# Max-block pipeline of the attention heads: deeper run-ahead, a new PSUM bank rotation around the max transpose, and an earlier hand-over of the max rows

A Trainium2 kernel in raw Bass, reviewed for correctness before it was run.

## The reference

~~~python
import numpy as np
import jax
import jax.numpy as jnp
def _softmax(x, axis=-1):
    return jax.nn.softmax(x, axis=axis)
def _gelu(x):
    return jax.nn.gelu(x, approximate=True)
def _silu(x):
    return jax.nn.silu(x)
def _sigmoid(x):
    return jax.nn.sigmoid(x)
def _layernorm(x, axis=-1, eps=1e-05):
    m = jnp.mean(x, axis=axis, keepdims=True)
    v = jnp.var(x, axis=axis, keepdims=True)
    return (x - m) / jnp.sqrt(v + eps)
def _scatter_add(tgt, idx, src, axis=0):
    return tgt.at[idx].add(src)
def _segment_sum(src, seg, n):
    return jax.ops.segment_sum(src, seg, n)
kernel_name = 'mk_xattn_ffn_d1_seqx_r8_882644'
def setup_inputs(seed: int=0):
    np.random.seed(seed)
    _w = jnp.asarray
    def _rec_inputs():
        import jax
        import jax.numpy as jnp
        _rk = jax.random.key(seed)
        x = -0.0003929 + 0.9999 * jax.random.normal(jax.random.fold_in(_rk, 1), (1, 1024, 128), jnp.float32)
        _lenS = 1024 - jax.random.randint(jax.random.fold_in(_rk, 7), (1,), 0, max(1, 1024 // 4) + 1, jnp.int32)
        _lenS2 = 6404 - jax.random.randint(jax.random.fold_in(_rk, 8), (1,), 0, max(1, 6404 // 4) + 1, jnp.int32)
        _ctx_768P = jax.random.normal(jax.random.fold_in(_rk, 11), (1, 16, 96), jnp.float32)
        _ctx_768c = jax.random.dirichlet(jax.random.fold_in(_rk, 511), 0.3 * jnp.ones((16,), jnp.float32), (1, 6404))
        _ctx_768t = jnp.einsum('bsk,bkd->bsd', _ctx_768c, _ctx_768P)
        _ctx_768t = _ctx_768t * jax.lax.rsqrt(jnp.mean(jnp.square(_ctx_768t)) + 1e-12) * 0.953939
        ctx_768 = -0.000630117 + 0.999904 * (_ctx_768t + 0.3 * jax.random.normal(jax.random.fold_in(_rk, 611), (1, 6404, 96), jnp.float32))
        return (x, ctx_768)
    x, ctx_768 = _rec_inputs()
    def _L0_xattn_setup():
        import jax, jax.numpy as jnp
        import numpy as np
        NUM_HEAD = 16
        LN_EPS = 1e-05
        def _layernorm(x, g, b):
            m = jnp.mean(x, axis=-1, keepdims=True)
            v = jnp.var(x, axis=-1, keepdims=True)
            return (x - m) * jax.lax.rsqrt(v + LN_EPS) * g + b
        B, T, N, D, L = (32, 64, 77, 128, 96)
        ks = jax.random.split(jax.random.key(seed), 6)
        s = 0.02
        return {'x': jax.random.normal(ks[0], (B, T, D), jnp.float32), 'xf': jax.random.normal(ks[1], (B, N, L), jnp.float32), 'q_w': jax.random.normal(ks[2], (D, D), jnp.float32) * s, 'q_b': jnp.zeros((D,), jnp.float32), 'k_w': jax.random.normal(ks[3], (L, D), jnp.float32) * s, 'k_b': jnp.zeros((D,), jnp.float32), 'v_w': jax.random.normal(ks[4], (L, D), jnp.float32) * s, 'v_b': jnp.zeros((D,), jnp.float32), 'ln_g': jnp.ones((D,), jnp.float32), 'ln_b': jnp.zeros((D,), jnp.float32), 'tln_g': jnp.ones((L,), jnp.float32), 'tln_b': jnp.zeros((L,), jnp.float32)}
    _L0_xattn_all = _L0_xattn_setup()
    _L0_xattn_in = {k: v for k, v in _L0_xattn_all.items() if k in ('q_w', 'q_b', 'k_w', 'k_b', 'v_w', 'v_b', 'ln_g', 'ln_b', 'tln_g', 'tln_b')}
    del _L0_xattn_all
    def _L0_ffn_setup():
        import jax, jax.numpy as jnp
        import numpy as np
        B, S, D, F, E, R, K = (1, 64, 128, 512, 8, 16, 2)
        SCALING = 32.0 / 16.0
        EPS = 1e-06
        def _forward(x, norm_w, w1, w3, w2, gate_w, a1, b1, a3, b3, a2, b2):
            Bq, Sq, Dq = x.shape
            nx = x * jax.lax.rsqrt(jnp.mean(x * x, axis=-1, keepdims=True) + EPS) * norm_w
            t = nx.reshape(-1, Dq)
            probs = jax.nn.softmax(t @ gate_w.T, axis=-1)
            topw, topi = jax.lax.top_k(probs, K)
            topw = topw / jnp.sum(topw, axis=-1, keepdims=True)
            weights = jnp.sum(jax.nn.one_hot(topi, E, dtype=t.dtype) * topw[..., None], axis=1)
            base1 = t @ w1.T
            base3 = t @ w3.T
            h1 = base1[None] + SCALING * jnp.einsum('etr,efr->etf', jnp.einsum('td,erd->etr', t, a1), b1)
            h3 = base3[None] + SCALING * jnp.einsum('etr,efr->etf', jnp.einsum('td,erd->etr', t, a3), b3)
            act = jax.nn.silu(h1) * h3
            out_e = jnp.einsum('etf,df->etd', act, w2) + SCALING * jnp.einsum('etr,edr->etd', jnp.einsum('etf,erf->etr', act, a2), b2)
            out = jnp.einsum('te,etd->td', weights, out_e)
            return out.reshape(Bq, Sq, Dq)
        key = jax.random.key(seed)
        ks = jax.random.split(key, 12)
        w = lambda k, shape: jax.random.normal(k, shape, dtype=jnp.float32) * 0.02
        return {'x': jax.random.normal(ks[0], (B, S, D), dtype=jnp.float32), 'norm_w': jnp.ones((D,), jnp.float32), 'w1': w(ks[1], (F, D)), 'w3': w(ks[2], (F, D)), 'w2': w(ks[3], (D, F)), 'gate_w': w(ks[4], (E, D)), 'a1': w(ks[5], (E, R, D)), 'b1': w(ks[6], (E, F, R)), 'a3': w(ks[7], (E, R, D)), 'b3': w(ks[8], (E, F, R)), 'a2': w(ks[9], (E, R, F)), 'b2': w(ks[10], (E, D, R))}
    _L0_ffn_all = _L0_ffn_setup()
    _L0_ffn_in = {k: v for k, v in _L0_ffn_all.items() if k in ('norm_w', 'w1', 'w3', 'w2', 'gate_w', 'a1', 'b1', 'a3', 'b3', 'a2', 'b2')}
    del _L0_ffn_all
    return {'x': x, 'ctx_768': ctx_768, 'L0_xattn_q_w': _L0_xattn_in['q_w'], 'L0_xattn_q_b': _L0_xattn_in['q_b'], 'L0_xattn_k_w': _L0_xattn_in['k_w'], 'L0_xattn_k_b': _L0_xattn_in['k_b'], 'L0_xattn_v_w': _L0_xattn_in['v_w'], 'L0_xattn_v_b': _L0_xattn_in['v_b'], 'L0_xattn_ln_g': _L0_xattn_in['ln_g'], 'L0_xattn_ln_b': _L0_xattn_in['ln_b'], 'L0_xattn_tln_g': _L0_xattn_in['tln_g'], 'L0_xattn_tln_b': _L0_xattn_in['tln_b'], 'L0_ffn_norm_w': _L0_ffn_in['norm_w'], 'L0_ffn_w1': _L0_ffn_in['w1'], 'L0_ffn_w3': _L0_ffn_in['w3'], 'L0_ffn_w2': _L0_ffn_in['w2'], 'L0_ffn_gate_w': _L0_ffn_in['gate_w'], 'L0_ffn_a1': _L0_ffn_in['a1'], 'L0_ffn_b1': _L0_ffn_in['b1'], 'L0_ffn_a3': _L0_ffn_in['a3'], 'L0_ffn_b3': _L0_ffn_in['b3'], 'L0_ffn_a2': _L0_ffn_in['a2'], 'L0_ffn_b2': _L0_ffn_in['b2']}
def reference(x, ctx_768, L0_xattn_q_w, L0_xattn_q_b, L0_xattn_k_w, L0_xattn_k_b, L0_xattn_v_w, L0_xattn_v_b, L0_xattn_ln_g, L0_xattn_ln_b, L0_xattn_tln_g, L0_xattn_tln_b, L0_ffn_norm_w, L0_ffn_w1, L0_ffn_w3, L0_ffn_w2, L0_ffn_gate_w, L0_ffn_a1, L0_ffn_b1, L0_ffn_a3, L0_ffn_b3, L0_ffn_a2, L0_ffn_b2):
    import jax
    import jax.numpy as jnp
    def _L0_xattn_ref(x, xf, q_w, q_b, k_w, k_b, v_w, v_b, ln_g, ln_b, tln_g, tln_b):
        import jax, jax.numpy as jnp
        import numpy as np
        NUM_HEAD = 16
        LN_EPS = 1e-05
        def _layernorm(x, g, b):
            m = jnp.mean(x, axis=-1, keepdims=True)
            v = jnp.var(x, axis=-1, keepdims=True)
            return (x - m) * jax.lax.rsqrt(v + LN_EPS) * g + b
        B, T, D = x.shape
        N = xf.shape[1]
        H = NUM_HEAD
        dh = D // H
        xn = _layernorm(x, ln_g, ln_b)
        xfn = _layernorm(xf, tln_g, tln_b)
        q = (xn @ q_w + q_b).reshape(B, T, H, dh)
        k = (xfn @ k_w + k_b).reshape(B, N, H, dh)
        v = (xfn @ v_w + v_b).reshape(B, N, H, dh)
        att = jnp.einsum('bthd,bnhd->btnh', q, k) / np.float32(np.sqrt(dh))
        w = jax.nn.softmax(att, axis=2)
        y = jnp.einsum('btnh,bnhd->bthd', w, v).reshape(B, T, D)
        return y
    def _L0_ffn_ref(x, norm_w, w1, w3, w2, gate_w, a1, b1, a3, b3, a2, b2):
        import jax, jax.numpy as jnp
        import numpy as np
        B, S, D, F, E, R, K = (1, 64, 128, 512, 8, 16, 2)
        SCALING = 32.0 / 16.0
        EPS = 1e-06
        def _forward(x, norm_w, w1, w3, w2, gate_w, a1, b1, a3, b3, a2, b2):
            Bq, Sq, Dq = x.shape
            nx = x * jax.lax.rsqrt(jnp.mean(x * x, axis=-1, keepdims=True) + EPS) * norm_w
            t = nx.reshape(-1, Dq)
            probs = jax.nn.softmax(t @ gate_w.T, axis=-1)
            topw, topi = jax.lax.top_k(probs, K)
            topw = topw / jnp.sum(topw, axis=-1, keepdims=True)
            weights = jnp.sum(jax.nn.one_hot(topi, E, dtype=t.dtype) * topw[..., None], axis=1)
            base1 = t @ w1.T
            base3 = t @ w3.T
            h1 = base1[None] + SCALING * jnp.einsum('etr,efr->etf', jnp.einsum('td,erd->etr', t, a1), b1)
            h3 = base3[None] + SCALING * jnp.einsum('etr,efr->etf', jnp.einsum('td,erd->etr', t, a3), b3)
            act = jax.nn.silu(h1) * h3
            out_e = jnp.einsum('etf,df->etd', act, w2) + SCALING * jnp.einsum('etr,edr->etd', jnp.einsum('etf,erf->etr', act, a2), b2)
            out = jnp.einsum('te,etd->td', weights, out_e)
            return out.reshape(Bq, Sq, Dq)
        return _forward(x, norm_w, w1, w3, w2, gate_w, a1, b1, a3, b3, a2, b2)
    x = x + _L0_xattn_ref(_layernorm(x, axis=-1), ctx_768, L0_xattn_q_w, L0_xattn_q_b, L0_xattn_k_w, L0_xattn_k_b, L0_xattn_v_w, L0_xattn_v_b, L0_xattn_ln_g, L0_xattn_ln_b, L0_xattn_tln_g, L0_xattn_tln_b)
    x = x + _L0_ffn_ref(_layernorm(x, axis=-1), L0_ffn_norm_w, L0_ffn_w1, L0_ffn_w3, L0_ffn_w2, L0_ffn_gate_w, L0_ffn_a1, L0_ffn_b1, L0_ffn_a3, L0_ffn_b3, L0_ffn_a2, L0_ffn_b2)
    return x
_drawn_inputs = setup_inputs
def setup_inputs(seed=0):
    import zlib
    import numpy as np
    out = dict(_drawn_inputs(seed))
    spreads = {'L0_xattn_q_b': (0.0, 0.8),
     'L0_xattn_k_b': (0.0, 0.8),
     'L0_xattn_v_b': (0.0, 0.1),
     'L0_xattn_ln_g': (1.0, 0.6),
     'L0_xattn_ln_b': (0.0, 0.8),
     'L0_xattn_tln_g': (1.0, 0.6),
     'L0_xattn_tln_b': (0.0, 0.39),
     'L0_ffn_norm_w': (1.0, 0.6)}
    factors = {'L0_xattn_q_w': 8.0,
     'L0_xattn_k_w': 8.0,
     'L0_ffn_w1': 3.978,
     'L0_ffn_w3': 3.64,
     'L0_ffn_w2': 3.641,
     'L0_ffn_gate_w': 8.0,
     'L0_ffn_a1': 8.0,
     'L0_ffn_b1': 8.0,
     'L0_ffn_a3': 8.0,
     'L0_ffn_b3': 8.0,
     'L0_ffn_a2': 8.0,
     'L0_ffn_b2': 8.0}
    for name, (base, spread) in spreads.items():
        noise = np.random.default_rng([zlib.crc32(name.encode()), seed]).standard_normal(out[name].shape)
        drawn = base * np.exp(spread * noise) if base else spread * noise
        out[name] = jnp.asarray(drawn.astype(out[name].dtype))
    for name, factor in factors.items():
        out[name] = (out[name] * factor).astype(out[name].dtype)
    return out
~~~

## The kernel before

This version passed the check below.

Parts that the change does not touch are left out, as marked.

~~~python
import numpy as np
import concourse.bass as bass
from concourse import mybir
from contextlib import ExitStack
def xattn_ffn(nc, x, ctx_in, q_w, q_b, k_w, k_b, v_w, v_b, ln_g, ln_b, tln_g, tln_b,
              norm_w, w1, w3, w2, gate_w, a1, b1, a3, b3, a2, b2, out):
    fp32 = mybir.dt.float32
    bf16 = mybir.dt.bfloat16
    ALU = mybir.AluOpType
    ACT = mybir.ActivationFunctionType
    AX = mybir.AxisListType
    T, D = x.shape[1], x.shape[2]
    NK, L = ctx_in.shape[1], ctx_in.shape[2]
    H = 16
    DH = D // H
    TA = T // 128
    NT = NK // 128
    NM = NT * 128
    NL = NK - NM
    HALF = T // 2
    F = w1.shape[0]
    FC = F // 128
    E, R = a1.shape[0], a1.shape[1]
    LN_EPS, RMS_EPS, LORA = 1e-5, 1e-6, 2.0
    QSCALE = float(1.0 / np.sqrt(np.float32(DH)))
    QROW = 32
    KR = QROW + 9 * DH
    VW = 32
    YW = DH + 1
    CT = 8
    CW = CT * 128
    NC = -(-NT // CT)
    MB = 512
    GT = MB // 128
    NB = -(-NM // MB)
    MAXB = NB * TA
    AHEAD = TA
    PR = 5
    PAIRS = NT // 2
    TERMS = [(i, j) for i in range(3) for j in range(3)][:128 // R]
    DOWN_LAG = FC + 2
    def chunk(c):
        return c * CW, min(CW, NM - c * CW)
    def group(g):
        return g * MB, min(MB, NM - g * MB)
    q_parts = nc.dram_tensor("q_parts", (H, 9 * DH, T), bf16, kind="Internal").ap()
    y_parts = nc.dram_tensor("y_parts", (2, H, YW, T), fp32, kind="Internal").ap()
    la_parts = nc.dram_tensor("la_parts", (2, 3, E * R, T), bf16, kind="Internal").ap()
    lb_parts = nc.dram_tensor("lb_parts", (2, 3, E * R, F), bf16, kind="Internal").ap()
    k_parts = nc.dram_tensor("k_parts", (H, 3 * DH, NM), bf16, kind="Internal").ap()
    ctx = ExitStack()
    with ctx:
        def sb(name, shape, dt=fp32):
            return ctx.enter_context(nc.sbuf_tensor(name, shape, dt))
        def pb(name, shape, dt=fp32):
            return ctx.enter_context(nc.psum_tensor(name, shape, dt))
        def sem(name):
            return ctx.enter_context(nc.semaphore(name))
        x_sb = sb("x_sb", [128, TA, D])
        k_op = [sb(f"k_op{i}", [128, NM], bf16) for i in range(2)]
        q_exp = [sb(f"q_exp{i}", [128, T], bf16) for i in range(2)]
        q_max = [sb(f"q_max{i}", [128, T], bf16) for i in range(2)]
        v_all = sb("v_all", [128, NT, D])
        v_head = [sb(f"v_head{i}", [128, NT, VW]) for i in range(2)]
        probs = sb("probs", [128, PR, T])
        blockmax = sb("blockmax", [128, TA, NB + 1])
        negmax = sb("negmax", [128, TA])
        mparts = sb("mparts", [128, TA, 2], bf16)
        mparts_all = sb("mparts_all", [128, H, TA, 2], bf16)
        left_scores = sb("left_scores", [128, TA, H * NL])
        left_max = sb("left_max", [128, TA, H])
        v_left = sb("v_left", [H * NL, H * YW])
        ident = sb("ident", [128, 128])
        ident_b = sb("ident_b", [128, 128], bf16)
        den_sel = sb("den_sel", [2 * H, H])
        sums = [sb(f"sums{i}", [128, HALF]) for i in range(2)]
        space1 = sb("space1", [128, 3 * E * F])
        ctx_sb = space1[:, 0:NT * L].rearrange("p (j l) -> p j l", l=L)
        kn_t = space1[0:L + 1, NT * L:NT * L + NM]
        q_t = space1[:, NT * L + NM:NT * L + NM + T]
        lb = space1[:, 0:E * F].bitcast(bf16).rearrange("p (m e f) -> p m e f", m=2, e=E)
        b_split = space1[:, E * F:E * F + 3 * F].bitcast(bf16).rearrange("p (j n) -> p j n", j=3)
        b_res = space1[:, E * F + 3 * F:E * F + 5 * F]
        w2e = space1[:, 2 * E * F:3 * E * F].rearrange("p (e f) -> p e f", e=E)
        space2 = sb("space2", [128, 7680])
        y_num = space2[:, 0:2 * T].rearrange("p (i t) -> p i t", i=2)
        y_den = space2[0:2 * H, 2 * T:3 * T]
# ... lines 88 to 97 left out
        ctx_left = sb("ctx_left", [NL, L])
        bn = sb("bn", [128, NT, 6])
        stat = sb("stat", [128, 4, NT])
        bnl = sb("bnl", [NL, 6])
        statl = sb("statl", [NL, 4])
# ... lines 103 to 116 left out
        QB, LNG, LNB, TLG, TLB, NW = range(6)
# ... lines 118 to 148 left out
        SC = pb("SC", [128, 2, T])
        MX = pb("MX", [128, 3, MB])
        AC = pb("AC", [128, HALF])
        SCB = SC[:, :, :].rearrange("p a (b c) -> p (a b) c", c=MB)
# ... lines 153 to 161 left out
        S = {n: sem(n) for n in names}
# ... lines 163 to 172 left out
        mb_done = sem("mb_done")
        mx_done = sem("mx_done")
        m_ready = sem("m_ready")
        dve_link = sem("dve_link")
# ... lines 177 to 182 left out
        PVC = 3
        block = ctx.enter_context(nc.Block())
        @block.sync
        def _(sp):
# ... lines 187 to 213 left out
            def load_q(dst, h, done):
                sp.dma_start(dst[QROW:KR, :], q_parts[h, :, :] if isinstance(h, int) else
                             q_parts[bass.ds(h, 1), :, :].rearrange("a r t -> (a r) t")).then_inc(done, 16)
            def load_k(par, h, c):
                n0, w = chunk(c)
                src = (k_parts[h, :, n0:n0 + w] if isinstance(h, int) else
                       k_parts[bass.ds(h, 1), :, n0:n0 + w].rearrange("a r n -> (a r) n"))
                for i in range(3):
                    r0 = QROW + 3 * DH * i
                    sp.dma_start(k_op[par][r0:r0 + 3 * DH, n0:n0 + w], src).then_inc(k_loaded[par][c], 16)
            sp.wait_ge(S["const_ready"], 1)
            load_q(q_max[0], 0, qm_loaded)
            load_q(q_exp[0], 0, q_loaded)
            sp.wait_ge(qm_loaded, 16)
            load_q(q_max[1], 1, qm_loaded)
            for c in range(NC):
                last_g = min(2 * c + 2, NB)
# ... lines 231 to 250 left out
            def head_loads(h, par, more):
                sp.wait_ge(st_done, h * NT + 1)
                load_q(q_exp[1 - par], h + 1, q_loaded)
                if more:
                    load_q(q_max[par], h + 2, qm_loaded)
                    for c in range(NC):
                        sp.wait_ge(st_done, h * NT + min(CT * (c + 1), NT))
                        load_k(par, h + 2, c)
            def store_sums(h, par):
                sp.wait_ge(acc_free, h + 2)
                for q in range(4):
                    dst = (y_parts[q // 2, h] if isinstance(h, int) else
                           y_parts[q // 2, bass.ds(h, 1)].rearrange("a r t -> (a r) t"))
                    sp.dma_start(dst[:, (q % 2) * HALF:(q % 2 + 1) * HALF],
# ... lines 265 to 293 left out
        def _(pool):
# ... lines 295 to 313 left out
            for i in range(2):
                g.memset(q_max[i][0:QROW, :], 0.0)
                g.memset(q_exp[i][0:QROW, :], 0.0)
                step(g.memset(k_op[i][0:QROW, :], 1.0))
# ... lines 318 to 346 left out
            def left_max_copy(h):
                g.tensor_copy(blockmax[:, :, NB:NB + 1], left_max[:, :, bass.ds(h, 1)]).then_inc(lm_ready, 1)
            def mparts_copy(h):
                g.tensor_copy(mparts_all[:, bass.ds(h, 1), :, :].rearrange("p h a s -> p (h a s)"),
# ... lines 351 to 362 left out
            for e in range(E + 1):
                if e < E:
                    if e >= 2:
                        pool.wait_ge(S["prep_ps"], 6 + e - 1)
                    g.tensor_scalar(masked[:, e % 2, :], b2_t[:, :], expert_mask[:, e:e + 1], None,
                                    ALU.mult).then_inc(S["masked_ready"], 1)
                if e >= 1:
# ... lines 370 to 385 left out
            for n_h in range(2 * E * FC):
                u, c = n_h // FC, n_h % FC
                pool.wait_ge(S["silu_ready"], n_h + 1)
                if c == 0 and u >= 2:
                    pool.wait_ge(S["down_ps"], u - 1)
                g.tensor_tensor(act_t[:, u % 2, c, :], silu_t[:, n_h % 2, :], uv_t[:, n_h % 2, 1, :],
                                ALU.mult).then_inc(S["act_ready"], 1)
        @block.scalar
        def _(act):
# ... lines 395 to 420 left out
            def k_first(gi):
                n0, w = group(gi)
                c, o = gi // 2, (gi % 2) * MB
                act.wait_ge(S["k_ps"], gi + 1)
                if c >= 2:
                    act.wait_ge(S["k_stored"], 48 * (c - 1))
                s.activation(k_split[c % 2][:, 0, o:o + w], SCB[:, 2 + gi % 2, 0:w], ACT.Copy).then_inc(S["k_hi"], 1)
            def k_second(gi):
                n0, w = group(gi)
                c, o = gi // 2, (gi % 2) * MB
                act.wait_ge(S["k_res"], gi + 1)
                s.activation(k_split[c % 2][:, 1, o:o + w], split_r[:, gi % 2, 0:w], ACT.Copy).then_inc(S["k_mid"], 1)
            for gi in range(NB + 2):
                if gi < NB:
                    kn_evac(gi)
                if gi == 1:
                    act.wait_ge(S["lt_ps"], 1)
                    s.activation(knl_t[0:L, :], AC[0:L, 0:NL], ACT.Identity, bias=cols[0:L, TLB:TLB + 1],
                                 scale=cols[0:L, TLG:TLG + 1]).then_inc(S["lt_ready"], 1)
                if 1 <= gi <= NB:
                    k_first(gi - 1)
                if gi >= 2:
                    k_second(gi - 2)
            for i in range(6):
                act.wait_ge(S["prep_ps"], i + 1)
                if i < 3:
                    s.activation(w_t[:, i, :], SCB[:, i % 4, :], ACT.Copy).then_inc(S["prep_ready"], 1)
                elif i < 5:
                    s.activation(b_t[:, i - 3, :], SCB[:, i % 4, :], ACT.Copy, scale=LORA).then_inc(S["prep_ready"], 1)
                else:
                    s.activation(b2_t[:, :], SCB[:, i % 4, 0:D], ACT.Copy)
                    s.activation(a_t[:, :, :].rearrange("p m n -> p (m n)"), SCB[:, i % 4, 128:128 + 2 * E * R], ACT.Copy)
                    s.activation(gate_t[:, :], SCB[:, i % 4, 384:384 + E], ACT.Copy).then_inc(S["prep_ready"], 1)
            for e in range(E):
                k = 6 + e
                act.wait_ge(S["prep_ps"], k + 1)
                s.activation(w2e[:, e, :], SCB[:, k % 4, :], ACT.Copy, scale=LORA).then_inc(S["prep_ready"], 1)
            def m_rows(par, h):
                act.wait_ge(mt_done, h + 1)
                s.activation(q_exp[par][0:2, :], MX[0:2, 2, :].bitcast(bf16), ACT.Copy).then_inc(mrow_ready, 1)
            act.sem_inc(exp_done, 2)
            act.sem_inc(acc_free, 1)
            m_rows(0, 0)
            def head(h, par, next_max):
                for j in range(NT):
                    if j == NT - 2 and next_max:
                        m_rows(1 - par, h + 1)
                    act.wait_ge(st_done, h * NT + j + 1)
                    act.wait_ge(pv_done, h * PAIRS + (j - PR) // 2 + 1 + PVC)
                    s.activation(probs[:, j % PR, :], SC[:, j % 2, :], ACT.Exp).then_inc(exp_done, 1)
                act.wait_ge(pv_done, (h + 1) * PAIRS + PVC)
                act.wait_ge(y_stored[par], 32 * (h - par) + 64)
                s.activation(sums[par][:, :], AC[:, :], ACT.Copy).then_inc(acc_free, 1)
            with act.Fori(0, H // 2 - 1) as i:
                head(i * 2, 0, True)
                head(i * 2 + 1, 1, True)
            head(H - 2, 0, True)
            head(H - 1, 1, False)
            act.wait_ge(S["lz_ready"], 1)
            s.activation(left_p, left_scores[:, :, :], ACT.Exp).then_inc(S["lp_ready"], 1)
            act.wait_ge(S["lpt_ps"], 1)
            s.activation(left_pt, MX[0:H * NL, 0:2, :].rearrange("p a b -> p (a b)"), ACT.Copy).then_inc(S["lpt_ready"], 1)
            act.wait_ge(S["var1_done"], 1)
            s.activation(rx[:, 0, :], mvx[:, :, 1], ACT.Sqrt).then_inc(S["sd1_done"], 1)
            act.wait_ge(S["ms_done"], 1)
            s.activation(rx[:, 1, :], gs[:, 0, :], ACT.Sqrt).then_inc(S["sd2_done"], 1)
            act.wait_ge(S["tt_ps"], 1)
            s.activation(t_t, SC[:, 0, :], ACT.Copy, scale=cols[:, NW:NW + 1]).then_inc(S["tt_ready"], 1)
            for m in range(2):
                act.wait_ge(S["la_ps"], m + 1)
                s.activation(la_split[m][:, 0, :], SC[:, 1 - m, :], ACT.Copy).then_inc(S["la_hi"], 1)
            for m in range(2):
                act.wait_ge(S["la_res_done"], m + 1)
                s.activation(la_split[m][:, 1, :], la_res[m], ACT.Copy).then_inc(S["la_mid"], 1)
            act.wait_ge(S["lg_sub"], 1)
            s.activation(gt[:, 1, :, :], gt[:, 0, :, :], ACT.Exp).then_inc(S["lg_exp"], 1)
            for n_b in range(4 * FC):
                hf, c, m = n_b // (2 * FC), n_b // 2 % FC, n_b % 2
                act.wait_ge(S["base_ps"], n_b + 1)
                s.activation(base[hf][:, c, m, :], SCB[:, n_b % 4, :], ACT.Copy).then_inc(S["base_ready"], 1)
            for n_h in range(2 * E * FC):
                act.wait_ge(S["uv_ready"], n_h + 1)
                if n_h >= 2:
                    act.wait_ge(S["act_ready"], n_h - 1)
                s.activation(silu_t[:, n_h % 2, :], uv_t[:, n_h % 2, 0, :], ACT.Silu).then_inc(S["silu_ready"], 1)
        @block.vector
        def _(dve):
            v = nc.vector
            n = 0
            def link(ins):
                nonlocal n
# ... lines 512 to 514 left out
            def stats(src, eps):
# ... lines 516 to 520 left out
                link(v.memset(statl[:, 3:4], 0.0))
                v.tensor_scalar(mvx[:, :, 1], mvx[:, :, 1], eps, None, ALU.add).then_inc(S["bn_done"], 1)
            def normalise(dst, src, i):
                link(v.reciprocal(rx[:, i, :], rx[:, i, :]))
# ... lines 525 to 537 left out
            dve.wait_ge(S["ctxl_in"], 16)
            for j in range(NT):
                v.bn_stats(bn[:, j, :], ctx_sb[:, j, :])
            link(v.bn_stats(bnl[:, :], ctx_left[:, :]))
# ... lines 542 to 546 left out
            link(v.tensor_scalar(stat[:, 3, :], stat[:, 3, :], 1.0 / L, LN_EPS, ALU.mult, ALU.add))
            link(v.tensor_scalar(statl[:, 1:2], statl[:, 1:2], LN_EPS, None, ALU.add))
            v.tensor_scalar(stat[:, 0, :], stat[:, 0, :], 0.5, None, ALU.mult)
            v.scalar_tensor_tensor(stat[:, 1, :], stat[:, 1, :], 0.25, stat[:, 3, :],
                                   ALU.mult, ALU.add).then_inc(S["cvar_done"], 1)
# ... lines 552 to 562 left out
            def ctx_norm(gi):
                for j in range(gi * GT, min(gi * GT + GT, NT)):
                    ins = v.tensor_scalar(ctx_sb[:, j, :], ctx_sb[:, j, :], stat[:, 0, j:j + 1],
                                          stat[:, 3, j:j + 1], ALU.subtract, ALU.mult)
                ins.then_inc(S["cn_ready"], 1)
            def k_residual(gi):
                n0, w = group(gi)
                c, o = gi // 2, (gi % 2) * MB
                dve.wait_ge(S["k_hi"], gi + 1)
                if gi >= 2:
                    dve.wait_ge(S["k_lo"], gi - 1)
                else:
                    dve.wait_ge(S["q_lo"], 1)
                v.tensor_tensor(split_r[:, gi % 2, 0:w], SCB[:, 2 + gi % 2, 0:w],
                                k_split[c % 2][:, 0, o:o + w], ALU.subtract).then_inc(S["k_res"], 1)
            def v_evac(gi):
                n0, w = group(gi)
                dve.wait_ge(S["v_ps"], gi + 1)
                v.tensor_copy(v_all[:, gi * GT:gi * GT + w // 128, :].rearrange("p j d -> p (j d)"),
                              MX[:, gi % 2, 0:w]).then_inc(S["v_ready"], 1)
            ctx_norm(0)
            ctx_norm(1)
            for gi in range(NB):
                if gi + 2 < NB:
                    ctx_norm(gi + 2)
                k_residual(gi)
                v_evac(gi)
                if gi == 1:
                    dve.wait_ge(S["lk_ps"], 1)
                    dve.wait_ge(S["masks_ready"], 1)
                    link(v.tensor_copy(kl_t[:, :], AC[:, 8:8 + NL]))
                    v.tensor_tensor(kl_bd[:, :, :], kl_t[:, :].unsqueeze(1).to_broadcast([128, H, NL]),
                                    head_mask[:, :].unsqueeze(2).to_broadcast([128, H, NL]),
                                    ALU.mult).then_inc(S["lk_ready"], 1)
                    dve.wait_ge(S["lv_ps"], 1)
                    v.tensor_tensor(v_left[:, 0:D].rearrange("p (h d) -> p h d", h=H),
                                    AC[0:H * NL, 128:256].rearrange("p (h d) -> p h d", h=H),
                                    left_mask[:, :].unsqueeze(2).to_broadcast([H * NL, H, DH]), ALU.mult)
                    v.tensor_copy(v_left[:, D:D + H], left_mask[:, :]).then_inc(S["lv_ready"], 1)
                    dve.wait_ge(S["ls_ps"], 1)
                    link(v.tensor_copy(left_scores[:, :, :].rearrange("p a n -> p (a n)"), AC[:, :]))
                    v.tensor_reduce(left_max[:, :, :], left_scores[:, :, :].rearrange("p a (h n) -> p a h n", n=NL),
                                    axis=AX.X, op=ALU.max).then_inc(S["ls_ready"], 1)
            def max_block(h, b):
                kb, a = b // TA, b % TA
                w = min(MB, NM - kb * MB)
                dve.wait_ge(mb_done, h * MAXB + b + 1)
                v.tensor_reduce(blockmax[:, a, kb:kb + 1], MX[:, b % 3, 0:w], axis=AX.X,
                                op=ALU.max).then_inc(mx_done, 1)
            def max_final(h):
                dve.wait_ge(mx_done, (h + 1) * MAXB)
                dve.wait_ge(lm_ready, h + 1)
                dve.wait_ge(ms_ready, h + 1)
                v.tensor_reduce(negmax[:, :], blockmax[:, :, :], axis=AX.X, op=ALU.max,
                                negate=True).then_inc(max_link, 1)
                dve.wait_ge(max_link, h * 2 + 1)
                v.tensor_copy(mparts[:, :, 0], negmax[:, :]).then_inc(max_link, 1)
                dve.wait_ge(max_link, h * 2 + 2)
                v.tensor_tensor(mparts[:, :, 1], negmax[:, :], mparts[:, :, 0], ALU.subtract).then_inc(m_ready, 1)
            dve.sem_inc(ms_ready, 1)
            for b in range(MAXB):
                max_block(0, b)
            max_final(0)
            for b in range(AHEAD):
                max_block(1, b)
            def head(h, more):
                for b in range(AHEAD, MAXB):
                    max_block(h + 1, b)
                max_final(h + 1)
                if more:
                    for b in range(AHEAD):
                        max_block(h + 2, b)
            with dve.Fori(0, H // 2 - 1) as i:
                head(i * 2, True)
                head(i * 2 + 1, True)
            head(H - 2, False)
            dve.wait_ge(ms_ready, H + 1)
            lz = left_scores[:, :, :].rearrange("p a (h n) -> p a h n", n=NL)
            for part in range(2):
                m = mparts_all[:, :, :, part].rearrange("p h a -> p a h").unsqueeze(3)
                ins = v.tensor_tensor(lz, lz, m.to_broadcast([128, TA, H, NL]), ALU.add)
                if part == 0:
                    link(ins)
            ins.then_inc(S["lz_ready"], 1)
            for a in range(TA):
                y = SCB[:, a % 4, 0:D].rearrange("p (h d) -> p h d", d=DH)
                dve.wait_ge(S["y_ps"], a + 1)
                link(v.reciprocal(rden[:, a % 2, :], SCB[:, a % 4, D:D + H]))
                link(v.tensor_tensor(tmp[:, a, :].rearrange("p (h d) -> p h d", d=DH), y,
                                     rden[:, a % 2, :].unsqueeze(2).to_broadcast([128, H, DH]), ALU.mult))
                link(v.tensor_tensor(x_sb[:, a, :], x_sb[:, a, :], tmp[:, a, :], ALU.add))
                dve.sem_inc(S["y_ready"], 1)
            for a in range(TA):
# ... lines 656 to 659 left out
            link(v.memset(statl[:, 3:4], 0.0))
            v.tensor_scalar(mvx[:, :, 1], mvx[:, :, 1], LN_EPS, None, ALU.add).then_inc(S["var1_done"], 1)
            dve.wait_ge(S["sd1_done"], 1)
            normalise(zt, x_sb, 0)
            link(v.tensor_tensor(tmp[:, :, :], zt, zt, ALU.mult))
            link(v.tensor_reduce(gs[:, 0, :], tmp[:, :, :], axis=AX.X, op=ALU.add))
            v.tensor_scalar(gs[:, 0, :], gs[:, 0, :], 1.0 / D, RMS_EPS, ALU.mult, ALU.add).then_inc(S["ms_done"], 1)
            dve.wait_ge(S["sd2_done"], 1)
# ... lines 668 to 676 left out
            def over_e(col):
                return col.unsqueeze(2).to_broadcast([128, TA, E])
            def e_max(dst, src):
                link(v.tensor_reduce(dst, src, axis=AX.X, op=ALU.max))
            lg = MX[:, 2, 0:TA * E].rearrange("p (a e) -> p a e", e=E)
            first_b = first[:, :].unsqueeze(1).to_broadcast([128, TA, E])
            dve.wait_ge(S["lg_ps"], 1)
            e_max(gs[:, 1, :], lg)
            v.tensor_tensor(gt[:, 0, :, :], lg, over_e(gs[:, 1, :]), ALU.subtract).then_inc(S["lg_sub"], 1)
            dve.wait_ge(S["lg_exp"], 1)
            link(v.tensor_reduce(gs[:, 2, :], gt[:, 1, :, :], axis=AX.X, op=ALU.add))
            link(v.reciprocal(gs[:, 2, :], gs[:, 2, :]))
            link(v.tensor_tensor(gt[:, 1, :, :], gt[:, 1, :, :], over_e(gs[:, 2, :]), ALU.mult))
# ... lines 690 to 705 left out
            def combine(u):
                e, hf = u // 2, u % 2
                dve.wait_ge(S["down_ps"], u + 1)
                for q in range(4):
                    a = hf * 4 + q
                    ins = v.scalar_tensor_tensor(x_sb[:, a, :], MX[:, u % 2, q * 128:(q + 1) * 128],
                                                 gt[:, 5, a, e:e + 1], x_sb[:, a, :], ALU.mult, ALU.add)
                link(ins)
                dve.sem_inc(S["down_used"], 1)
            for u in range(2 * E):
                for c in range(FC):
# ... lines 717 to 720 left out
                    v.tensor_tensor(uv_t[:, n_h % 2, :, :].rearrange("p m t -> p (m t)"), SC[:, n_h % 2, :],
                                    base[u % 2][:, c, :, :].rearrange("p m t -> p (m t)"),
                                    ALU.add).then_inc(S["uv_ready"], 1)
                    if c == 2 and u >= 2:
                        combine(u - 2)
            combine(2 * E - 2)
# ... lines 727 to 729 left out
        def _(pe):
# ... lines 731 to 742 left out
            def ctx_transpose(gi):
                pe.wait_ge(S["cn_ready"], gi + 1)
                if gi >= 2:
                    pe.wait_ge(S["kn_ready"], gi - 1)
                for j in range(gi * GT, min(gi * GT + GT, NT)):
                    o = (j - gi * GT) * 128
                    ins = p.transpose(SCB[0:L, gi % 2, o:o + 128], ctx_sb[:, j, :], ident[:, :])
# ... lines 750 to 757 left out
            def v_project(gi):
# ... lines 759 to 761 left out
                for o in range(0, w, 128):
                    ins = p.matmul(MX[:, gi % 2, o:o + 128], kn_t[:, n0 + o:n0 + o + 128], vw_sb[:, :],
                                   start=True, stop=True)
                ins.then_inc(S["v_ps"], 1)
# ... lines 766 to 776 left out
                    pe.wait_ge(S["lt_ready"], 1)
                    p.matmul(AC[:, 8:8 + NL], kw_sb[:, :], knl_t[:, :], start=True, stop=True).then_inc(S["lk_ps"], 1)
                    pe.wait_ge(S["lk_ready"], 1)
                    pe.wait_ge(S["lrep_ready"], 1)
                    p.matmul(AC[0:H * NL, 128:256], knl_rep[:, :, :].rearrange("p h n -> p (h n)"), vw_sb[:, :],
                             start=True, stop=True).then_inc(S["lv_ps"], 1)
                    pe.wait_ge(S["lv_ready"], 1)
                    for a in range(TA):
                        ins = p.matmul(AC[:, a * H * NL:(a + 1) * H * NL], q_t[:, a * 128:(a + 1) * 128],
                                       kl_bd[:, :, :].rearrange("p h n -> p (h n)"), start=True, stop=True)
                    ins.then_inc(S["ls_ps"], 1)
            def prep(k):
                bank = SCB[:, k % 4, :]
                if k == 0:
                    pe.wait_ge(S["ffn_in"], 16 * 16)
                if k >= 4:
                    pe.wait_ge(S["prep_ready"], k - 3)
                else:
                    pe.wait_ge(S["kn_ready"], NB)
                    pe.wait_ge(S["k_res"], NB)
                if k < 3:
                    for c in range(FC):
                        ins = p.transpose(bank[:, c * 128:(c + 1) * 128], w_nat[:, k, c * 128:(c + 1) * 128], ident[:, :])
                elif k < 5:
                    for c in range(FC):
                        ins = p.transpose(bank[:, c * 128:(c + 1) * 128], b_nat[:, k - 3, c, :], ident[:, :])
                elif k == 5:
                    p.transpose(bank[:, 0:D], b2_nat[:, :, :].rearrange("p e r -> p (e r)"), ident[:, :])
                    for m in range(2):
                        p.transpose(bank[:, 128 * (m + 1):128 * (m + 2)], a_nat[:, m, :], ident[:, :])
                    ins = p.transpose(bank[:, 384:384 + E], gate_nat[:, :], ident[0:E, 0:E])
                else:
                    e = k - 6
                    pe.wait_ge(S["masked_ready"], e + 1)
                    for c in range(FC):
                        ins = p.matmul(bank[:, c * 128:(c + 1) * 128], a2_nat[:, c * 128:(c + 1) * 128],
                                       masked[:, e % 2, :], start=True, stop=True)
                ins.then_inc(S["prep_ps"], 1)
            def max_block(par, h, b):
                kb, a = b // TA, b % TA
                n0, w = group(kb)
                if a == 0 and kb % 2 == 0:
                    pe.wait_ge(k_loaded[par][kb // 2], (h + 2 - par) * 24)
                if b == 0:
                    pe.wait_ge(qm_loaded, (h + 1) * 16)
                if b == 2:
                    if not (isinstance(h, int) and h == 0):
                        pe.wait_ge(mrow_ready, h)
                elif not (isinstance(h, int) and h == 0 and b < 2):
                    pe.wait_ge(mx_done, h * MAXB + (b - 2 if b > 2 else b - 1))
                p.matmul(MX[:, b % 3, 0:w], q_max[par][0:KR, a * 128:(a + 1) * 128],
                         k_op[par][0:KR, n0:n0 + w], start=True, stop=True).then_inc(mb_done, 1)
            def max_transpose(h):
                pe.wait_ge(m_ready, h + 1)
                for a in range(TA):
                    ins = p.transpose(MX[0:2, 2, :].bitcast(bf16)[:, a * 128:(a + 1) * 128], mparts[:, a, :],
                                      ident_b[:, :])
                ins.then_inc(mt_done, 1)
            pe.wait_ge(S["v_ready"], NB)
            steps = 6 + E
            done = 0
            for b in range(MAXB):
                max_block(0, 0, b)
                if b % 3 == 2 and done < steps:
                    prep(done)
                    done += 1
            while done < steps:
                prep(done)
                done += 1
            max_transpose(0)
            for b in range(AHEAD):
                max_block(1, 1, b)
            pe.wait_ge(S["prep_ready"], steps)
            pe.wait_ge(S["ls_ready"], 1)
            pe.sem_inc(pv_done, PVC)
            def scores(par, h, j):
                if j == 0:
                    pe.wait_ge(mrow_ready, h + 1)
                    pe.wait_ge(q_loaded, (h + 1) * 16)
                pe.wait_ge(exp_done, h * NT + j + 1)
                for hf in range(2):
                    ins = p.matmul(SC[:, j % 2, hf * HALF:(hf + 1) * HALF], k_op[par][0:KR, j * 128:(j + 1) * 128],
                                   q_exp[par][0:KR, hf * HALF:(hf + 1) * HALF], start=True, stop=True)
                ins.then_inc(st_done, 1)
            def v_products(par, h, k):
                if k == 0:
                    pe.wait_ge(vh_ready, h + 1)
                    pe.wait_ge(acc_free, h + 1)
                pe.wait_ge(exp_done, h * NT + 2 * k + 2 + 2)
                for q in range(4):
                    j, hf = 2 * k + q // 2, q % 2
                    ins = p.matmul(AC[32 * q:32 * q + VW, :], v_head[par][:, j, :],
                                   probs[:, j % PR, hf * HALF:(hf + 1) * HALF],
                                   start=(k == 0), stop=(k == PAIRS - 1))
                ins.then_inc(pv_done, 1)
            def head(par, h, next_max, more):
                stream = []
                rest = lambda: None
                if next_max:
                    stream += [lambda b=b: max_block(1 - par, h + 1, b) for b in range(AHEAD, MAXB)]
                    if more:
                        stream += [lambda b=b: max_block(par, h + 2, b) for b in range(2)]
                        stream += [lambda: max_transpose(h + 1), rest]
                        stream += [lambda b=b: max_block(par, h + 2, b) for b in range(2, AHEAD)]
                    else:
                        stream += [lambda: max_transpose(h + 1)]
                at = 0
                def some(slot):
                    nonlocal at
                    upto = -(-len(stream) * (slot + 1) // (4 * PAIRS))
                    while at < upto:
                        stream[at]()
                        at += 1
                for k in range(PAIRS):
                    scores(par, h, 2 * k)
                    some(4 * k)
                    scores(par, h, 2 * k + 1)
                    some(4 * k + 1)
                    if k >= 1:
                        v_products(par, h, k - 1)
                    some(4 * k + 3)
                v_products(par, h, PAIRS - 1)
            with pe.Fori(0, H // 2 - 1) as i:
                head(0, i * 2, True, True)
                head(1, i * 2 + 1, True, True)
            head(0, H - 2, True, False)
            head(1, H - 1, False, False)
            pe.wait_ge(S["lp_ready"], 1)
            for a in range(TA):
                ins = p.transpose(MX[0:H * NL, a // 4, (a % 4) * 128:(a % 4 + 1) * 128], left_p[:, a, :], ident[:, :])
            ins.then_inc(S["lpt_ps"], 1)
            pe.wait_ge(S["lpt_ready"], 1)
            pe.wait_ge(exp_done, H * NT + 2)
            for a in range(TA):
                if a >= 4:
                    pe.wait_ge(S["y_ready"], a - 3)
                p.matmul(SCB[:, a % 4, 0:H * YW], left_pt[:, a * 128:(a + 1) * 128],
                         v_left[:, :], start=True, stop=False, skip_group_check=True)
                if a == 0:
                    pe.wait_ge(y_loaded, 48)
                for i in range(2):
                    p.matmul(SCB[:, a % 4, 0:D], y_num[:, i, a * 128:(a + 1) * 128], ident[:, :],
                             start=False, stop=False, skip_group_check=True)
                p.matmul(SCB[:, a % 4, D:D + H], y_den[:, a * 128:(a + 1) * 128], den_sel[:, :],
                         start=False, stop=True, skip_group_check=True).then_inc(S["y_ps"], 1)
            pe.wait_ge(S["tn_ready"], 1)
            for a in range(TA):
                ins = p.transpose(SC[:, 0, a * 128:(a + 1) * 128], zt[:, a, :], ident[:, :])
# ... lines 925 to 931 left out
            for a in range(TA):
                ins = p.matmul(MX[:, 2, a * E:(a + 1) * E], t_t[:, a * 128:(a + 1) * 128], gate_t[:, :],
                               start=True, stop=True)
            ins.then_inc(S["lg_ps"], 1)
# ... lines 936 to 944 left out
            def up(u, c):
                e, hf = u // 2, u % 2
                n_h = u * FC + c
                if n_h >= 2:
                    pe.wait_ge(S["uv_ready"], n_h - 1)
                if hf == 0 and c == 0:
                    pe.wait_ge(la_loaded[e], 6 * 16)
                for m in range(2):
# ... lines 953 to 955 left out
            def down(u, q):
# ... lines 957 to 961 left out
                for c in range(FC):
                    ins = p.matmul(MX[:, u % 2, q * 128:(q + 1) * 128], act_t[:, u % 2, c, q * 128:(q + 1) * 128],
                                   w2e[:, e, c * 128:(c + 1) * 128], start=(c == 0), stop=(c == FC - 1))
                if q == 3:
# ... lines 966 to 972 left out
_INS = ['x', 'ctx_768', 'L0_xattn_q_w', 'L0_xattn_q_b', 'L0_xattn_k_w', 'L0_xattn_k_b', 'L0_xattn_v_w',
# ... lines 974 to 976 left out
def kernel(**inputs):
# ... lines 978 to 981 left out
    for name in _INS:
        a = np.ascontiguousarray(inputs[name])
        arrays[f"in_{name}"] = a
        args.append(nc.dram_tensor(f"in_{name}", a.shape, mybir.dt.from_np(a.dtype), kind="ExternalInput").ap())
    out = nc.dram_tensor("out_0", tuple(inputs["x"].shape), mybir.dt.float32, kind="ExternalOutput").ap()
    xattn_ffn(nc, *args, out)
    r = _run(nc, [arrays], core_ids=[0])
    return r.results[0]["out_0"]
~~~

## The change

The row-max pass for later heads runs further ahead: `AHEAD` grows from `TA` to `2 * TA`, so 16 blocks of head h+2 are computed during head h. `mx_bank` sends the first four blocks of a head to banks 0 and 1, so bank 2 stays free for the max transpose and the tensor engine can keep working while the scalar engine collects the rows. That makes the `rest` placeholder unnecessary. `ROWS_AT = NT - 6` has the scalar engine copy the next head's max rows earlier, so the new head and the blocks held behind `mrow_ready` do not wait on it.

~~~diff
--- before.py
+++ after.py
@@ -33,13 +33,16 @@
     MB = 512
     GT = MB // 128
     NB = -(-NM // MB)
     MAXB = NB * TA
-    AHEAD = TA
+    AHEAD = 2 * TA
+    ROWS_AT = NT - 6
     PR = 5
     PAIRS = NT // 2
     TERMS = [(i, j) for i in range(3) for j in range(3)][:128 // R]
     DOWN_LAG = FC + 2
+    def mx_bank(b):
+        return b % 2 if b < 4 else (b - 2) % 3
     def chunk(c):
         return c * CW, min(CW, NM - c * CW)
     def group(g):
         return g * MB, min(MB, NM - g * MB)
@@ -462,9 +465,9 @@
             act.sem_inc(acc_free, 1)
             m_rows(0, 0)
             def head(h, par, next_max):
                 for j in range(NT):
-                    if j == NT - 2 and next_max:
+                    if j == ROWS_AT and next_max:
                         m_rows(1 - par, h + 1)
                     act.wait_ge(st_done, h * NT + j + 1)
                     act.wait_ge(pv_done, h * PAIRS + (j - PR) // 2 + 1 + PVC)
                     s.activation(probs[:, j % PR, :], SC[:, j % 2, :], ACT.Exp).then_inc(exp_done, 1)
@@ -606,9 +609,9 @@
             def max_block(h, b):
                 kb, a = b // TA, b % TA
                 w = min(MB, NM - kb * MB)
                 dve.wait_ge(mb_done, h * MAXB + b + 1)
-                v.tensor_reduce(blockmax[:, a, kb:kb + 1], MX[:, b % 3, 0:w], axis=AX.X,
+                v.tensor_reduce(blockmax[:, a, kb:kb + 1], MX[:, mx_bank(b), 0:w], axis=AX.X,
                                 op=ALU.max).then_inc(mx_done, 1)
             def max_final(h):
                 dve.wait_ge(mx_done, (h + 1) * MAXB)
                 dve.wait_ge(lm_ready, h + 1)
@@ -818,14 +821,17 @@
                 if a == 0 and kb % 2 == 0:
                     pe.wait_ge(k_loaded[par][kb // 2], (h + 2 - par) * 24)
                 if b == 0:
                     pe.wait_ge(qm_loaded, (h + 1) * 16)
-                if b == 2:
-                    if not (isinstance(h, int) and h == 0):
+                at_start = isinstance(h, int) and h == 0
+                if b == 4:
+                    if not at_start:
                         pe.wait_ge(mrow_ready, h)
-                elif not (isinstance(h, int) and h == 0 and b < 2):
-                    pe.wait_ge(mx_done, h * MAXB + (b - 2 if b > 2 else b - 1))
-                p.matmul(MX[:, b % 3, 0:w], q_max[par][0:KR, a * 128:(a + 1) * 128],
+                elif b in (2, 3):
+                    pe.wait_ge(mx_done, h * MAXB + b - 1)
+                elif not (at_start and b < 2):
+                    pe.wait_ge(mx_done, h * MAXB + b - 2)
+                p.matmul(MX[:, mx_bank(b), 0:w], q_max[par][0:KR, a * 128:(a + 1) * 128],
                          k_op[par][0:KR, n0:n0 + w], start=True, stop=True).then_inc(mb_done, 1)
             def max_transpose(h):
                 pe.wait_ge(m_ready, h + 1)
                 for a in range(TA):
@@ -870,14 +876,13 @@
                                    start=(k == 0), stop=(k == PAIRS - 1))
                 ins.then_inc(pv_done, 1)
             def head(par, h, next_max, more):
                 stream = []
-                rest = lambda: None
                 if next_max:
                     stream += [lambda b=b: max_block(1 - par, h + 1, b) for b in range(AHEAD, MAXB)]
                     if more:
                         stream += [lambda b=b: max_block(par, h + 2, b) for b in range(2)]
-                        stream += [lambda: max_transpose(h + 1), rest]
+                        stream += [lambda: max_transpose(h + 1)]
                         stream += [lambda b=b: max_block(par, h + 2, b) for b in range(2, AHEAD)]
                     else:
                         stream += [lambda: max_transpose(h + 1)]
                 at = 0
~~~

## The check

The check is the build for the chip, then a run in the instruction-level simulator with its race detector on. The run must end, and the outputs must be finite and agree with the reference within bounds. The ways it can end:

A. it passes
B. a data race: two accesses to the same memory (SBUF, PSUM or DRAM) that nothing orders, a PSUM bank conflict among them
C. a semaphore race: a wait that different increments can meet, or an increment or clear that is not ordered with a wait and can change what the wait sees
D. deadlock or hang: instructions wait on each other for ever, whether the build finds the cycle, the simulator stops, or the run times out
E. NaN or inf turns up in an output or on the way
F. wrong values: finite, but they differ from the reference by more than the check allows
G. a read of memory that was never written or still holds another tile's data, or an access out of bounds
H. the build refuses the kernel: no space, an operand or instruction that the hardware rules do not allow, or a check of the builder such as low-precision accumulation
I. the chip stops the program with an error

## The review, before the run

Constants: NT = 50, PAIRS = 25, NB = 13, MAXB = 104, AHEAD = 16 (was 8), ROWS_AT = 44 (was 48).

**MX banks.** Blocks 0..7 go to banks 0,1,0,1,2,0,1,2, and blocks 101, 102, 103 to 0, 1, 2.
- Block 0 needs the previous head's block 101; `h * MAXB + b - 2` covers exactly that.
- Block 1 needs 102, which is covered.
- Blocks 2 and 3 need 0 and 1; `h * MAXB + b - 1` gives that.
- Block 4 is the first to reuse bank 2 after the transpose and waits `mrow_ready, h`.
- From block 5 on, the reuse distance is three and the wait covers b-3.
- The transpose waits `m_ready`, which follows every reduce of its head, so bank 2 is free.
- The vector engine uses the same `mx_bank(b)` in the same block order. Safe.

**Operands.** Blocks 0..15 use kb 0 and 1, both inside chunk 0, so the one `k_loaded` wait at b = 0 still covers them. `q_max[par]` is reloaded only after head h's first score, when all of head h's max blocks are long finished. Safe.

**q_exp rows 0:2.** `m_rows` writes the other parity, last read by head h-1's scores. Those are finished, since each exp waits `st_done`. The loads fill rows 32 and up. Safe.

**blockmax.** `max_final` still precedes the next head's blocks on the vector engine. Counts per head stay at 104, and prologue and loop agree on AHEAD. Safe.

**Order between tensor and scalar engines.** This deserves the least trust. The scalar engine now blocks in `m_rows` before exp 44, waiting `mt_done`. `exp_done` starts at 2, so `scores(j)` waits for exp j-2, and `scores(46)`, the first instruction of k = 23, needs exp 44. `max_transpose(h + 1)` must therefore be issued before k = 23, by slot 91. `upto` is ceil(len·(slot+1)/100).

*Loop heads, more = True.*
- The stream has 88 + 2 + 1 + 14 = 105 entries, with the transpose at index 90.
- Slot 85 gives ceil(90.3) = 91, so it is issued in k = 21, before `scores(44)`.
- Block 4 of h+2 is index 93, issued at slot 88. It waits for `m_rows`, which needs only exp 43 and the transpose. Exp 43 needs score 43 and value products through 19, all already issued. No cycle.

*Head 14, `head(0, H - 2, True, False)`.*
- With more = False the stream is 88 blocks plus the transpose: 89 entries, transpose last at index 88.
- Slot 91 gives ceil(81.88) = 82, and slot 97 gives 88. Only slot 99, at the very end of k = 24, issues the transpose.
- The scalar engine runs `head(H - 2, 0, True)`, so `next_max` is set. It finishes exp 43, leaving `exp_done` = 2 + 700 + 44 = 746, and then waits `mt_done` ≥ 16 while the count is 15.
- The tensor engine passes `v_products(21)`, which needs 746, runs the stream up to 82 entries, and stops in `scores(46)` on `exp_done` ≥ 747.
- The transpose lies behind that wait in the same in-order stream. Nothing else increments `exp_done` or `mt_done`, so both engines wait for ever.

The old numbers explain why the earlier version ran. Its last stream had 97 entries, and the transpose was also at slot 99. The scalar engine stopped only at j = 48, and `scores(49)` and `v_products(23)` need only exp 47. ROWS_AT = 44 suits the 105-entry stream but not the final one. The hang is independent of timing and data.

No unordered access was found in the heads that run before this point. Numerics and dtypes are untouched.

A 0.03, B 0.02, C 0.01, D 0.92, E 0.003, F 0.01, G 0.003, H 0.003, I 0.001.

Forecast: D

## The result

The version deadlocked.

~~~text
DeadlockException: Deadlock detected!
simulate(): machine quiescent with 56 timeline(s) still parked — deadlock:
  core 0 I-1780: parked on SemWait { wait: SyncWait { sync_type: semaphore, id: 219, ant_name: Some("mt_done"), wait_mode: sem_ge_imm, wait_value: Some(16), wait_reg: None }, receive_overhead_ns: 8 }
  core 0 I-1782: parked on DeviceAcquire { device: Engine { engine: Activation, component: WAIT_STAGE }, role: OTHER, parts: DeviceParts { mask: 65535, mode: 0 } }
  core 0 I-3771: parked on SemWait { wait: SyncWait { sync_type: semaphore, id: 214, ant_name: Some("mb_done"), wait_mode: sem_ge_imm, wait_value: Some(1659), wait_reg: None }, receive_overhead_ns: 7 }
  core 0 I-3773: parked on DeviceAcquire { device: Engine { engine: DVE, component: WAIT_STAGE }, role: OTHER, parts: DeviceParts { mask: 65535, mode: 0 } }
  core 0 I-3775: parked on DeviceAcquire { device: Engine { engine: DVE, component: WAIT_STAGE }, role: OTHER, parts: DeviceParts { mask: 65535, mode: 0 } }
  core 0 I-3777: parked on DeviceAcquire { device: Engine { engine: DVE, component: WAIT_STAGE }, role: OTHER, parts: DeviceParts { mask: 65535, mode: 0 } }
  core 0 I-3779: parked on DeviceAcquire { device: Engine { engine: DVE, component: WAIT_STAGE }, role: OTHER, parts: DeviceParts { mask: 65535, mode: 0 } }
  core 0 I-3781: parked on DeviceAcquire { device: Engine { engine: DVE, component: WAIT_STAGE }, role: OTHER, parts: DeviceParts { mask: 65535, mode: 0 } }
  core 0 I-3784: parked on DeviceAcquire { device: Engine { engine: DVE, component: WAIT_STAGE }, role: OTHER, parts: DeviceParts { mask: 65535, mode: 0 } }
  core 0 I-432: parked on SemWait { wait: SyncWait { sync_type: semaphore, id: 213, ant_name: Some("acc_free"), wait_mode: sem_ge_imm, wait_value: Some(16), wait_reg: None }, receive_overhead_ns: 0 }
  core 0 I-6893: parked on DeviceAcquire { device: Engine { engine: PE, component: WAIT_STAGE }, role: OTHER, parts: DeviceParts { mask: 65535, mode: 0 } }
  core 0 I-6893: parked on SemWait { wait: SyncWait { sync_type: semaphore, id: 211, ant_name: Some("exp_done"), wait_mode: sem_ge_imm, wait_value: Some(747), wait_reg: None }, receive_overhead_ns: 29 }
  core 0 I-6894: parked on DeviceAcquire { device: Engine { engine: PE, component: WAIT_STAGE }, role: OTHER, parts: DeviceParts { mask: 65535, mode: 0 } }
  core 0 I-6896: parked on DeviceAcquire { device: Engine { engine: PE, component: WAIT_STAGE }, role: OTHER, parts: DeviceParts { mask: 65535, mode: 0 } }
[cut]
~~~

## The repair

A later version passed the same check. Against the failing version:

~~~diff
--- before.py
+++ after.py
@@ -882,19 +882,19 @@
                     if more:
                         stream += [lambda b=b: max_block(par, h + 2, b) for b in range(2)]
                         stream += [lambda: max_transpose(h + 1)]
                         stream += [lambda b=b: max_block(par, h + 2, b) for b in range(2, AHEAD)]
                     else:
                         stream += [lambda: max_transpose(h + 1)]
                 at = 0
                 def some(slot):
                     nonlocal at
-                    upto = -(-len(stream) * (slot + 1) // (4 * PAIRS))
+                    upto = min(-(-(MAXB + 1) * (slot + 1) // (4 * PAIRS)), len(stream))
                     while at < upto:
                         stream[at]()
                         at += 1
                 for k in range(PAIRS):
                     scores(par, h, 2 * k)
                     some(4 * k)
                     scores(par, h, 2 * k + 1)
                     some(4 * k + 1)
                     if k >= 1:
~~~

## Why

**The fault.** In `head(0, H - 2, True, False)` the tensor engine issues head 15's max transpose too late for the new scalar-engine position of `m_rows`. Two lines clash: `if j == ROWS_AT and next_max:` with `ROWS_AT = NT - 6` = 44, and the pacing line `upto = -(-len(stream) * (slot + 1) // (4 * PAIRS))`, which spreads whatever stream it is given over the slot numbers 0 to 99.

**Code order.** Take head 14.
- Scalar engine: exp 43, then `m_rows(1, 15)`, which waits `mt_done` ≥ 16, then exp 44.
- Tensor engine: `scores` for tile 46 at the start of k = 23, and only later `max_transpose(15)`, at slot 99 in k = 24.
- `scores` 46 waits `exp_done` ≥ 14·50 + 46 + 1 = 747, which only exp 44 supplies.
- `max_transpose(15)` is the sixteenth increment of `mt_done`.

The scalar wait stands before exp 44 and needs the transpose. The tensor wait stands before the transpose and needs exp 44. Both streams are in order, so neither moves.

**Why slot 99.** With `more` false the stream has 104 − 16 = 88 blocks plus the transpose, 89 entries, with the transpose at index 88. Slot 91, the last before k = 23, reaches ceil(89·92/100) = 82. Slot 97 reaches 88 and slot 99 reaches 89.

**Against the message.**
- Scalar engine: `mt_done` ≥ 16.
- Tensor engine: `exp_done` ≥ 747. The count is 2 + 700 + 44 = 746.
- Vector engine: `mb_done` ≥ 1659 = 15·104 + 98 + 1, so it waits for block 98 of head 15. The 82 entries issued are blocks 16 to 97, and block 98 is the first one missing.
- `acc_free` ≥ 16 is `store_sums` for head 14 waiting for the end of that head.

The last two are consequences.

**Why the looped heads ran.** Their stream has 88 + 2 + 1 + 14 = 105 entries with the transpose at index 90. Slot 85 reaches it, in k = 21. By the same arithmetic the old `AHEAD` with `ROWS_AT = NT - 6` would have hung in the looped heads as well: 106 entries, index 98, slot 92, already past `scores` 46 (not run). The deeper run-ahead is what made the earlier hand-over possible there. It did not help the last stream, because a shorter stream is simply stretched.

**Why the version before passed.** Its last stream also put the transpose at slot 99, but `m_rows` stood at j = 48. `scores` 49 and `v_products` 23 both need 750, which exp 47 supplies, so the tensor engine reached slot 99.

**The repair.** `upto = min(-(-(MAXB + 1) * (slot + 1) // (4 * PAIRS)), len(stream))` paces every stream as if it had 105 entries and caps it at its length.
- Last max-producing head: slot 83 gives ceil(105·84/100) = 89, so the transpose is issued in k = 20, before `scores` 42.
- Looped heads: nothing changes, since their length is 105.
- Head 15: its empty stream stays at 0.

This is a cure: the transpose now stands before `scores` 46 in tensor-engine order, so the cycle no longer exists. The check passed with that line alone changed.

`mx_bank`, the reworked `mx_done` and `mrow_ready` waits, the vector engine's bank index and the removal of `rest` have nothing to do with the hang. All of them are kept in the passing version.

**Not settled.** Restoring `NT - 2` with the new `AHEAD` should also remove this cycle in head 14, but it would not cure the kernel: in the looped heads block 4 of h+2, issued at slot 88 before `scores(45)`, would wait for an `m_rows` that stands behind exp 47 (not run). No run shows either version's time.

## On a chip

It should hang on a chip too: two in-order instruction streams wait on semaphores that only each other's later instructions raise, and the Trainium skill's "Debugging Trainium Hangs" lists an unsatisfiable set of semaphore waits as a usual cause of a kernel hang. This rests on the code and that page; no chip run is shown.

## The review in hindsight

The review chose D and named the exact cycle. The deciding step was refusing to let the looped heads stand for all heads. After clearing the 105-entry stream it recounted the one with `more` false: "89 entries, transpose last at index 88" and "Only slot 99, at the very end of k = 24, issues the transpose."

It also set a deadline first. It derived from the two initial `exp_done` increments that `scores(46)` is the first tensor instruction to need exp 44, so the transpose had to be out "by slot 91". Comparing 82 entries with that deadline settled the matter.

The waits in the message match its numbers: `mt_done` 16, `exp_done` 747, and the 82 issued entries, with which `mb_done` 1659 agrees. The counts 15 and 746 come from the code; the message does not print them. Its account of why the old version ran also holds by the same arithmetic. No real flaw appears in the parts that the run reached.

## What to carry to other kernels

When a wait on one engine is moved earlier, find the first instruction on the other engine that depends on what lies behind that wait, and check that the awaited work is issued before it. If issue positions are scaled by the length of a list, work them out for every variant of that list, the peeled last iterations included: here the 105-entry stream met the deadline and the 89-entry one missed it. Pacing by a fixed length with a cap kept the shorter variant from being stretched here; the issue position of each variant must still be compared with its deadline.
